# A change to a kernel

A Trainium2 kernel in raw Bass. Each change is traced through the code before it is run; then its result is given, and at the end why.

## The inputs

From the reference program:

~~~python
kernel_name = 'mk_prb_d1_jaxref_r4_de8ee5'
~~~

The reference program's inputs, by name, type and shape:

~~~text
L0_attn_X: float32 [8, 512, 256]
L0_attn_Wq: float32 [16, 256, 128]
L0_attn_bq: float32 [16, 128]
L0_attn_Wk: float32 [16, 256, 128]
L0_attn_bk: float32 [16, 128]
L0_attn_Wv: float32 [16, 256, 64]
L0_attn_bv: float32 [16, 64]
L0_attn_Wo: float32 [1024, 256]
L0_attn_bo: float32 [256]
L0_attn_gamma: float32 [256]
L0_attn_beta: float32 [256]
L0_attn_lam: float32 []
L0_ffn_switch_w: float32 [256, 8]
L0_ffn_switch_b: float32 [8]
L0_ffn_w1: float32 [8, 256, 1024]
L0_ffn_b1: float32 [8, 1024]
L0_ffn_w2: float32 [8, 1024, 256]
L0_ffn_b2: float32 [8, 256]
~~~

## The kernel

This version passes the check below. Parts that the changes do not touch are left out, as marked.

~~~python
from contextlib import ExitStack
import concourse.bass as bass
from concourse import mybir
F32 = mybir.dt.float32
F32R = mybir.dt.float32r
I32 = mybir.dt.int32
U32 = mybir.dt.uint32
ALU = mybir.AluOpType
ACT = mybir.ActivationFunctionType
AXX = mybir.AxisListType.X
P, LOG_P = 128, 7
B, S, E = 8, 512, 256
H, D = 16, 64
T = B * S
NT = T // P
KT = E // P
EPS = 1e-5
SCALE = float(D) ** -0.5
OUT_SCALE = 1.0 - 0.8
NE, F = 8, 1024
# ... lines 21 to 26 left out
FS = FFN_TILE // P
PAIRS = H // 2
QT = S // P
TPP = 2 * QT
ITERS = B * PAIRS // 2
WQK = KT * 2 * 2 * P
WPAIR = WQK + KT * 2 * D
C_ID, C_UP, C_T = 0, P, 2 * P
C_TOKEN = C_T + FFN_TILES
CONSTS = C_TOKEN + NT
WHOLE = PAIRS // 2
SC = SLOTS // P
M_HIGH, M_UNIT = P, P + 48
M_PAIR = M_UNIT + NT
MARKS = M_PAIR + NE * PAIR_TILES
def width(n):
    return FS if n < PAIR_TILES else 1
MOMENT_STEPS, RECIPROCAL_STEP = 9, 5
def moments_first(nc, step, stats, mom):
    v = nc.vector
    mean, dif, ve, rec = (mom[:, k, :] for k in (0, 2, 3, 4))
    v.tensor_tensor(mean, stats[:, :, 1], stats[:, :, 4], ALU.add)
    v.tensor_tensor(dif, stats[:, :, 1], stats[:, :, 4], ALU.subtract)
    step(v.tensor_tensor(ve, stats[:, :, 2], stats[:, :, 5], ALU.add))
    v.tensor_scalar(mean, mean, 0.5, None, ALU.mult)
    v.tensor_scalar(dif, dif, 0.5, None, ALU.mult)
    step(v.tensor_scalar(ve, ve, 1.0 / E, EPS, ALU.mult, ALU.add))
    step(v.tensor_tensor(dif, dif, dif, ALU.mult))
    step(v.tensor_tensor(ve, ve, dif, ALU.add))
    step(v.reciprocal(rec, ve))
def moments_second(nc, dve, step, mom, s_root, roots):
    v = nc.vector
    rstd, dif, ve, root = (mom[:, k, :] for k in (1, 2, 3, 5))
    dve.wait_ge(s_root, roots)
    step(v.tensor_tensor(dif, root, root, ALU.mult))
    step(v.tensor_tensor(dif, dif, ve, ALU.mult))
    step(v.tensor_scalar(dif, dif, -0.5, 1.5, ALU.mult, ALU.add))
    step(v.tensor_tensor(rstd, root, dif, ALU.mult))
GROUP = 2 * P
GROUPS = T // GROUP
PER_BATCH = S // GROUP
X_PAIRS, X_STEP = (3, 5), 3
MAGIC, NEWTON = 1597463007.0, 3
WARM = (12, 8)
LATER_STEPS = QT + 7 + 3 * NEWTON
EX = 3
WVC = 2 * P + NE
ROUTE_FROM = 452
ROUTE_OPS = (1,) * 8 + (0, 0, 2, 1) + (2,) * 8 + (1,) * 6 + (2,) * 2 + (1,) * 5
ONE_HOTS_FROM = 480
POOL_HOTS = 20
def front_stage(nc, ins, wp_d, xn_d, oW_d, oP_d, consts, slot_u, prob, tile_expert, token, ahead, s_ost):
    with ExitStack() as ctx:
        def sb(name, shape, dt=F32):
            return ctx.enter_context(nc.sbuf_tensor(name, shape, dt))
        def ps(name, shape):
            return ctx.enter_context(nc.psum_tensor(name, shape, F32))
        def sem(name):
            return ctx.enter_context(nc.semaphore(name))
        def then(first, second):
            with ExitStack() as early:
                was = [early.enter_context(nc.sbuf_tensor(*x)) for x in first]
            return was, [ctx.enter_context(nc.sbuf_tensor(*x)) for x in second]
        tne = [P, NT, NE]
# ... lines 91 to 96 stand in the diff
                for name, shape in (
                    ("xl_last", [P, KT, S]), ("ex_r", tne), ("oh", tne), ("inc", [P, NE, NT]), ("exc", [P, NE, NT]),
                    ("ones", [P, P]), ("col", [P, NT]), ("den", [P, NT]), ("line", [P, NT]), ("column", [P, NT]),
                    ("column_u", [P, NT]), ("high_hot", [P, NT, SC]), ("low_hot", [P, NT, P]),
                    ("marks", [P, MARKS]), ("plan", [P, 14 * NE])))
        sb("x_home", [P, 2, T])
        flat = exr[:, :, :].rearrange("p t e -> p (t e)")
        units_of = flat[:, 0:NE * NT].rearrange("p (e j) -> p e j", j=NT)
        pairs_of = flat[:, 0:NE * PAIR_TILES].rearrange("p (e j) -> p e j", j=PAIR_TILES)
        past = flat[:, 0:FFN_TILES * NE].rearrange("p (n e) -> p n e", e=NE)
        lg = sb("lg", tne)
        xh = [sb(f"xh{b}", [P, KT, S], F32R) for b in range(2)]
        w = [sb(f"w{j}", [P, 2, WQK], F32R) for j in range(2)]
        raw = [sb(f"raw{j}", [P, WQK]) for j in range(2)]
        wv_raw, wv = then([(f"wv_raw{a}", [P, 2, KT, WVC], F32) for a in range(2)],
                          [(f"wv{a}", [P, 2, KT, WVC], F32R) for a in range(2)])
        bias = sb("bias", [P, PAIRS, 4])
        bias_of = {"q": 0, "k": 2}
        bv = sb("bv", [P, PAIRS * P])
        lam = sb("lam", [P, 1])
        parts = {"q": [sb(f"q_parts{u}", [P, 2, S], F32R) for u in range(2)],
                 "k": [sb(f"k_parts{u}", [P, 2, S], F32R) for u in range(2)]}
        qs = [[sb(f"qs{j}{u}", [P, 2, S], F32R) for u in range(2)] for j in range(2)]
        ks = [[sb(f"ks{j}{u}", [P, 2, 2, S], F32R) for u in range(2)] for j in range(2)]
        v = [sb(f"v{a}", [P, QT, 2 * P]) for a in range(2)]
        stats = [sb(f"stats{i}", [P, QT, 6]) for i in range(2)]
        mom = [sb(f"mom{i}", [P, 8, QT]) for i in range(2)]
        ex = sb("e", [P, EX, 2, S])
        pm = sb("pm", [P, 4, S])
        oT = ahead.oT
        oT_whole = oT[:, 0, :, :].bitcast(F32)
        pT = [[sb(f"pT{j}{u}", [P, QT, S]) for u in range(2)] for j in range(2)]
        nmax = sb("nmax", [P, 2, 2])
        rsum, rrec = sb("rsum", [P, 4, 2]), sb("rrec", [P, 4, 2])
        sw, swb, weight = sb("sw", [P, KT, NE]), sb("swb", [P, NE]), sb("weight", [P, NE])
        units, pairs, pair_end, pair_stop, pair_base, less, singles, single_end, limit, single_at, shift = (
            plan[:, k * NE:(k + 1) * NE] for k in range(11))
        te_f = plan[:, 11 * NE:11 * NE + FFN_TILES]
        p_score = [ps(f"p_score{a}", [P, 2, S]) for a in range(2)]
        p_tr, p_pv = ps("p_tr", [P, QT, P]), ps("p_pv", [P, S])
        p_proj = [ps(f"p_proj{a}", [P, S]) for a in range(2)]
        pX = [(p_score[0][:, n, :] if n < PER_BATCH else p_pv[:, :]).rearrange("p (k s) -> p k s", s=GROUP)
              for n in range(PER_BATCH + 1)]
        p_token = p_proj[0][:, 0:SC]
        ahead.p_last = p_pv
        pC, pR = (p_proj[1][:, a * NT * NE:(a + 1) * NT * NE].rearrange("p (t e) -> p t e", e=NE) for a in range(2))
        s_const, s_sw, s_bias = sem("n_const"), sem("n_sw"), sem("n_bias")
        s_x = [sem(f"n_x{n}") for n in range(GROUPS)]
        s_xst, s_stat, s_m, s_root, s_xn = sem("n_xst"), sem("n_stat"), sem("n_mom"), sem("n_root"), sem("n_xn")
        s_xnd, s_later = sem("n_xnd"), sem("n_later")
        s_xtr, s_swhi, s_swlo = sem("n_xtr"), sem("n_swhi"), sem("n_swlo")
        s_raw, s_rawv = [sem(f"w_raw{a}") for a in range(2)], [sem(f"w_rawv{a}") for a in range(2)]
        s_wvhi, s_wvlo = sem("w_vhi"), sem("w_vlo")
        s_wqs = sem("w_qs")
        s_wqhi, s_wqlo, s_wst = sem("w_qhi"), sem("w_qlo"), [sem(f"w_st{j}") for j in range(2)]
        s_ones, s_slots, s_hot, s_table, s_token, s_hot_dve = (sem(f"r_{x}") for x in ("ones", "slots", "hot", "table", "token", "hot_dve"))
# ... lines 153 to 158 stand in the diff
        s_score, s_max, s_exp = sem("a_score"), sem("a_max"), sem("a_exp")
        s_rec, s_e2, s_comb = sem("a_rec"), sem("a_e2"), sem("a_comb")
        s_tr, s_pT, s_pv, s_ohi, s_o = sem("a_tr"), sem("a_pT"), sem("a_pv"), sem("a_ohi"), sem("a_o")
        s_lam, s_bq, s_bv = sem("a_lam"), sem("a_bq"), sem("a_bv")
        ident = consts[:, C_ID:C_ID + P]
        upper = consts[:, C_UP:C_UP + P]
        LAG = 4
        DUPS = 8
        NPAIRS = 2 * ITERS
        STEPS = NPAIRS * TPP
        SHIFTED, ONEHOT = 2, 8
        EXP_STEP, RANK_STEP, ONES_STEP = ROUTE_FROM + 2, ROUTE_FROM + 10, ROUTE_FROM - TPP
        RANK_PAIR = RANK_STEP // TPP
        ORDER = ("q0", "k0", "q1", "k1")
# ... lines 173 to 178 stand in the diff
        def low_hot_of(c):
            return low_hot[:, c, :]
        def batch_of(pair):
            return pair // PAIRS
        def whole(pair):
            return pair % PAIRS < WHOLE
        def parted(pair):
            return pair // PAIRS * (PAIRS - WHOLE) + pair % PAIRS - WHOLE + 1
        def one_hot(engine, c, s_done):
            engine.tensor_scalar(low_hot_of(c), marks[:, 0:P], line[:, c:c + 1], None, ALU.is_equal)
            engine.tensor_scalar(high_hot[:, c, :], marks[:, M_HIGH:M_HIGH + SC], column[:, c:c + 1],
                                 consts[:, C_TOKEN + c:C_TOKEN + c + 1], ALU.is_equal, ALU.mult).then_inc(s_done, 1)
        def weights(j, part, what, u, k):
            o = (0 if what == "q" else KT * 2 * P) + k * 2 * P + u * P
            return w[j][:, part, o:o + P]
        def x_part(batch, part, k, a, b):
            if part == 0:
                return xh[batch % 2][:, k, a:b]
            return xl[batch % 2][:, k, a:b]
        def wv_of(pair, part, of=wv):
# ... lines 199 to 204 stand in the diff
            own = bank_of(n, "v")
            if n == 0:
                return [(p_tr[:, :, :].rearrange("p k s -> p (k s)"), 0), (p_pv[:, :], 0)]
            return [(own[:, :], 0), (p_pv[:, :], 0)] if with_logits(n) else [(own[:, :], 0), (own[:, :], 2 * P)]
        def raw_x(n):
            a = n % PER_BATCH * GROUP
            return xn[:, :, a:a + GROUP]
        def bank_of_x(n):
            return pX[min(n, PER_BATCH)]
        def group_at(pair):
            if pair % PAIRS in X_PAIRS and batch_of(pair) + 1 < B:
                return PER_BATCH * (batch_of(pair) + 1) + X_PAIRS.index(pair % PAIRS)
            return None
        def normed(n):
            return 2 * n + 2 - PER_BATCH if n >= PER_BATCH else n + 1
        x_v = ins["x"].rearrange("(n s p) e -> n p s e", s=2, p=P)
        xn_v = xn_d.rearrange("(n s p) e -> n p s e", s=2, p=P)
        HALF = KT * 2 * P
        def spread_by(queue, u, what, pair, maps=range(2)):
            j = pair % 2
            src = parts[what][u]
            for m in maps:
# ... lines 227 to 234 stand in the diff
                                        a[:, :, :].bitcast(F32)).then_inc(s_dup[j][u], 16)
        block = ctx.enter_context(nc.Block())
        @block.sync
        def _(sp):
            def load_x(n):
                if n >= PER_BATCH and n % PER_BATCH == 0:
                    sp.wait_ge(s_xst, 16 * n)
                    sp.wait_ge(s_xtr, n)
                sp.dma_start(raw_x(n), x_v[n]).then_inc(s_x[n], 16)
            def load_raw(pair):
                if pair >= 2:
                    sp.wait_ge(s_wqlo, 2 * (pair - 2) + 2)
                sp.dma_start(raw[pair % 2][:, :], ins["w_attn"][pair, :, 0:WQK]).then_inc(s_raw[pair % 2], 16)
            def load_raw_v(pair):
                if pair >= 4:
                    sp.wait_ge(s_vp, 2 * (pair // 2 - 2) + 2)
                    sp.wait_ge(s_wst[pair % 2], 32 * ((pair - 4) // 2 + 1))
                sp.dma_start(wv_of(pair, 1, wv_raw),
                             ins["w_attn"][pair, :, WQK:WPAIR].rearrange("p (k d) -> p k d", d=P)
                             ).then_inc(s_rawv[pair % 2], 16)
            def store_w(pair):
                j = pair % 2
                sp.wait_ge(s_wvlo, pair + 1)
                sp.dma_start(wp_d[pair, :, :, WQK:WPAIR].rearrange("p a (k d) -> p a k d", d=P),
                             wv[pair // 2 % 2][:, :, :, j * P:(j + 1) * P].bitcast(F32)).then_inc(s_wst[j], 16)
                sp.wait_ge(s_wqlo, 2 * pair + 2)
                sp.dma_start(wp_d[pair, :, :, 0:WQK], w[j][:, :, :].bitcast(F32)).then_inc(s_wst[j], 16)
            def load_w(pair):
                j = pair % 2
                sp.wait_ge(s_proj, 4 * (pair - 2) + 4)
                if pair < PAIRS + 2:
                    sp.wait_ge(s_wst[j], 32 * (PAIRS // 2))
                sp.dma_start(w[j][:, :, :].bitcast(F32), wp_d[pair % PAIRS, :, :, 0:WQK]).then_inc(s_w[j], 16)
            def load_wv(it):
                a = it % 2
                sp.wait_ge(s_vp, 2 * (it - 2) + 2)
                for c in range(2):
                    if it < QT + 2:
                        sp.wait_ge(s_wst[c], 32 * (it - 1))
                    sp.dma_start(wv[a][:, :, :, c * P:(c + 1) * P].bitcast(F32),
                                 wp_d[(2 * it + c) % PAIRS, :, :, WQK:WPAIR].rearrange("p a (k d) -> p a k d", d=P)
                                 ).then_inc(s_wv[a], 16)
            def spread(u, what, pair):
                n = 4 * pair + 2 * u + (what == "k")
                sp.wait_ge(s_lo, n + 1)
                spread_by(sp, u, what, pair)
            def store_o(pair):
                batch = batch_of(pair)
                sp.wait_ge(s_o, pair + 1)
                h, a, b = pair % PAIRS, batch * PER_BATCH, (batch + 1) * PER_BATCH
                if whole(pair):
                    sp.dma_start(oW_d[:, a:b, h, :], oT_whole).then_inc(s_ost, 16)
                else:
                    sp.dma_start(oP_d[:, a:b, h - WHOLE, :, :], oT[:, :, :, :].bitcast(F32)).then_inc(s_ost, 16)
            load_x(0)
            load_x(1)
            sp.dma_start(consts[:, :], ins["consts"]).then_inc(s_const, 16)
            load_raw(0)
            sp.dma_start(bias[:, :, :], ins["attn_bias"]).then_inc(s_bias, 16)
            sp.dma_start(lam[:, :], ins["lam"]).then_inc(s_bias, 16)
            load_raw_v(0)
            load_raw(1)
            load_raw_v(1)
# ... lines 298 to 314 left out
            for pair in range(NPAIRS):
                if pair == NPAIRS - PAIRS:
# ... lines 317 to 320 left out
                if pair + 1 < NPAIRS:
# ... lines 322 to 329 left out
                if pair + 1 < NPAIRS:
# ... lines 331 to 335 left out
                if pair + 1 < NPAIRS:
                    spread(1, "k", pair + 1)
                if PAIRS <= pair + 3 < NPAIRS:
# ... lines 339 to 343 left out
            sp.wait_ge(s_proj, 4 * NPAIRS)
            sp.wait_ge(s_vp, NPAIRS)
# ... lines 346 to 351 left out
            store_o(NPAIRS - 2)
        @block.gpsimd
        def _(pool):
# ... lines 355 to 368 left out
            for e in range(NE):
                last_op = nc.gpsimd.memset(weight[:, e:e + 1], float(NE - e))
            last_op.then_inc(s_ones, 1)
# ... lines 372 to 388 left out
                nc.gpsimd.tensor_scalar(e2, e2, rrec[:, g % 4, 1:2], lam[:, 0:1], ALU.mult, ALU.mult).then_inc(s_e2, 1)
                if g == 4:
                    low_v(2)
                if st == 6 and pair + 3 < PAIRS:
                    low_v(pair + 3)
                if pair + 2 < PAIRS:
                    if st == 3:
                        low_qk(pair + 2, 0)
                    if st == 5:
                        low_qk(pair + 2, 1)
                if st == X_STEP and group_at(pair):
                    store_xn(group_at(pair))
                if g == ONES_STEP:
                    pool.wait_ge(s_proj, 4 * (pair + 1))
                    pool.wait_ge(s_xst, 16 * GROUPS)
                    nc.gpsimd.memset(ones[:, :], 1.0).then_inc(s_ones, 1)
                if 0 <= g - ONE_HOTS_FROM < POOL_HOTS:
                    if g == ONE_HOTS_FROM:
                        pool.wait_ge(s_slots, 1)
                        pool.wait_ge(s_marks, 16)
                    one_hot(nc.gpsimd, g - ONE_HOTS_FROM, s_hot)
                if g == STEPS - 4:
                    pool.wait_ge(s_token, 1)
                    pool.wait_ge(s_xst, 16 * GROUPS)
                    ahead.gather(pool, 0, 0)
                if g == STEPS - 3:
                    ahead.gather(pool, 0, 1)
            for s in range(FS):
                ahead.gather(pool, 1, s)
        @block.scalar
        def _(act):
            def high_v(pair):
                act.wait_ge(s_rawv[pair % 2], 16 * (pair // 2 + 1))
                nc.scalar.copy(wv_of(pair, 0), wv_of(pair, 1, wv_raw)).then_inc(s_wvhi, 1)
            def scale_q(pair):
                act.wait_ge(s_raw[pair % 2], 16 * (pair // 2 + 1))
                wq = raw[pair % 2][:, 0:HALF]
                nc.scalar.activation(wq, wq, ACT.Identity, scale=SCALE).then_inc(s_wqs, 1)
            def high_qk(pair, half):
                a, b = half * HALF, (half + 1) * HALF
                if half == 0:
                    act.wait_ge(s_wqs, pair + 1)
                    if pair >= 2:
                        act.wait_ge(s_proj, 4 * (pair - 2) + 4)
                        act.wait_ge(s_wst[pair % 2], 32 * (pair // 2))
                nc.scalar.copy(w[pair % 2][:, 0, a:b], raw[pair % 2][:, a:b]).then_inc(s_wqhi, 1)
            def root():
                act.wait_ge(s_m, RECIPROCAL_STEP)
                nc.scalar.activation(mom[0][:, 5, :], mom[0][:, 4, :], ACT.Sqrt).then_inc(s_root, 1)
            def normalise(n):
                act.wait_ge(s_m, MOMENT_STEPS + 1)
                tile = raw_x(n)[:, 0, :]
                nc.scalar.activation(tile, tile, ACT.Identity, bias=mom[0][:, 6, 2 * n:2 * n + 1],
                                     scale=mom[0][:, 1, 2 * n:2 * n + 1]).then_inc(s_xn, 1)
            def x_high(n):
                batch, c = n // PER_BATCH, n % PER_BATCH * GROUP
                act.wait_ge(s_xtr, n + 1)
                if batch >= 2:
                    act.wait_ge(s_proj, 4 * PAIRS * (batch - 1))
                    act.wait_ge(s_vp, PAIRS * (batch - 1))
                nc.scalar.copy(xh[batch % 2][:, :, c:c + GROUP], bank_of_x(n)).then_inc(s_xhi, 1)
            def high_part(pair, what):
                n = 4 * pair + ORDER.index(what)
                u, j = int(what[1]), pair % 2
# ... lines 453 to 458 stand in the diff
                nc.scalar.activation(parts[what[0]][u][:, 0, :], bank_of(pair, what)[:, :],
                                     ACT.Identity, bias=b).then_inc(s_hi, 1)
            def copy_pT(g):
                pair, st = g // TPP, g % TPP
                act.wait_ge(s_tr, g + 1)
                if st == 0 and pair >= 2:
                    act.wait_ge(s_pv, pair - 1)
                qt = st % QT
                nc.scalar.copy(pT[pair % 2][st // QT][:, :, qt * P:(qt + 1) * P], p_tr[:, :, :]).then_inc(s_pT, 1)
            def copy_o(pair):
                act.wait_ge(s_pv, pair + 1)
                if pair >= 1:
                    act.wait_ge(s_ost, 16 * pair)
                if whole(pair):
                    nc.scalar.copy(oT_whole, p_pv[:, :].rearrange("p (g s) -> p g s", s=GROUP)).then_inc(s_o, 1)
                else:
                    nc.scalar.copy(oT[:, :, 0, :], p_pv[:, :].rearrange("p (g s) -> p g s", s=GROUP)).then_inc(s_ohi, 1)
            root()
            for n in range(PER_BATCH):
                normalise(n)
            scale_q(0)
            high_qk(0, 0)
            for n in range(PER_BATCH):
                x_high(n)
            high_qk(0, 1)
            high_v(0)
            high_part(0, "q0")
            high_part(0, "k0")
            act.wait_ge(s_lo, 2)
            spread_by(act, 0, "k", 0, (0,))
            act.wait_ge(s_sw, 16)
            nc.scalar.copy(wv[0][:, 0, :, 2 * P:WVC], sw[:, :, :]).then_inc(s_swhi, 1)
            high_part(0, "q1")
            high_part(0, "k1")
            high_v(1)
            scale_q(1)
            high_qk(1, 0)
            high_qk(1, 1)
            for g in range(STEPS):
                pair, st = g // TPP, g % TPP
                if st == 2 and pair >= 2:
                    copy_o(pair - 2)
                what = AT_STEP.get(st - 1)
                if what and pair + 1 < NPAIRS:
                    high_part(pair + 1, what)
                if st == X_STEP + 1 and group_at(pair):
                    x_high(group_at(pair))
                if g >= LAG:
                    copy_pT(g - LAG)
                for m in range(2):
                    act.wait_ge(s_max, g + 1)
                    if m == 0 and g >= EX:
                        act.wait_ge(s_comb, g - EX + 1)
                    nc.scalar.activation(ex[:, g % EX, m, :], p_score[g % 2][:, m, :], ACT.Exp,
                                         bias=nmax[:, g % 2, m:m + 1],
                                         accum_out=rsum[:, g % 4, m:m + 1]).then_inc(s_exp, 1)
                if g == EXP_STEP:
                    act.wait_ge(s_rd, SHIFTED)
                    nc.scalar.activation(exr[:, :, :], lg[:, :, :], ACT.Exp).then_inc(s_re, 1)
                if g == 3:
                    high_v(2)
                if st == 5 and pair + 3 < PAIRS:
                    high_v(pair + 3)
# ... lines 522 to 541 left out
            copy_o(NPAIRS - 2)
# ... lines 543 to 550 left out
        def _(dve):
# ... lines 552 to 631 left out
            def routing():
# ... lines 633 to 669 left out
                for e in range(NE):
                    last_op = vec.tensor_tensor_scan(inc[:, e, :], ones[:, 0:NT], cnt[:, e, :], 0.0,
                                                     ALU.mult, ALU.add)
                step(last_op)
# ... lines 674 to 785 left out
            def add_bv(n):
# ... lines 787 to 790 left out
                rows = bv[:, 2 * P * (it % QT):2 * P * (it % QT + 1)]
                banks = v_banks(n)
                if not with_logits(n):
                    vec.tensor_tensor(v[it % 2][:, 2 * half:2 * half + 2, :],
                                      banks[0][0].rearrange("p (t d) -> p t d", d=2 * P),
                                      rows.unsqueeze(1).to_broadcast([P, 2, 2 * P]), ALU.add).then_inc(s_v, 1)
                    return
                for s, (bank, o) in enumerate(banks):
                    t = n // PAIRS * QT + 2 * half + s
                    vec.tensor_tensor(lg[:, t, :], bank[:, 2 * P:WVC], swb[:, :], ALU.add).then_inc(s_lg, 1)
                    last_op = vec.tensor_tensor(v[it % 2][:, 2 * half + s, :], bank[:, 0:2 * P], rows, ALU.add)
                last_op.then_inc(s_v, 1)
# ... lines 803 to 829 left out
            for g in range(STEPS):
# ... lines 831 to 834 left out
                vec.tensor_reduce(nmax[:, g % 2, :], p_score[g % 2][:, :, :], AXX, ALU.max,
# ... lines 836 to 839 left out
                if what and pair + 1 < NPAIRS:
# ... lines 841 to 846 left out
                if st == V_STEP + 1 and pair + 1 < NPAIRS:
# ... lines 848 to 883 left out
            low_o(NPAIRS - 2)
# ... lines 885 to 889 left out
        def _(pe):
            def transpose_x(n):
# ... lines 892 to 896 left out
                for k in range(KT):
                    for s in range(2):
                        last_op = nc.tensor.transpose(bank_of_x(n)[:, k, s * P:(s + 1) * P],
                                                      raw_x(n)[:, s, k * P:(k + 1) * P], ident)
                last_op.then_inc(s_xtr, 1)
# ... lines 902 to 904 left out
                for _ in range(count):
                    nc.tensor.transpose(p_tr[:, 0, :], ident, ident)
            def ranks():
                pe.wait_ge(s_ones, 2)
                pe.wait_ge(s_lo, 4 * (RANK_PAIR + 1) + 3)
                pe.wait_ge(s_rd, ONEHOT)
                nc.tensor.matmul(pR, upper, oh[:, :, :], start=True, stop=True)
                nc.tensor.matmul(pC, ones[:, :], oh[:, :, :], start=True, stop=True).then_inc(s_rank, 1)
            def project(pair, what):
                n = 4 * pair + ORDER.index(what)
                j, u, batch = pair % 2, int(what[1]), batch_of(pair)
                bank = bank_of(pair, what)
                if what == "q0":
                    if pair >= 1:
                        pe.wait_ge(s_lo, 4 * pair - 1)
                    if pair == RANK_PAIR + 2:
                        pe.wait_ge(s_rd, ONEHOT + 3)
                    if pair < PAIRS:
                        pe.wait_ge(s_wqlo, 2 * pair + 1)
                    else:
                        pe.wait_ge(s_w[j], 16 * ((pair - PAIRS) // 2 + 1))
                    pe.wait_ge(s_xlo, PER_BATCH * (batch + 1))
                elif what == "k0":
                    if pair >= 1:
                        pe.wait_ge(s_lo, 4 * pair)
                    if pair < PAIRS:
                        pe.wait_ge(s_wqlo, 2 * pair + 2)
                elif what == "q1":
                    pe.wait_ge(s_lo, 4 * pair + 2)
                elif pair >= 1:
                    pe.wait_ge(s_v, pair + 1)
                else:
                    pe.wait_ge(s_lo, 1)
                for k in range(KT):
                    for c, (a, b) in enumerate(((0, 0), (0, 1), (1, 0))):
                        last_op = nc.tensor.matmul(bank[:, :], weights(j, a, what[0], u, k), x_part(batch, b, k, 0, S),
                                                   start=(k == 0 and c == 0), stop=(k == KT - 1 and c == 2))
                last_op.then_inc(s_proj, 1)
            def values(n):
                it, half = n // 2, n % 2
                batch, columns = batch_of(2 * it), WVC if with_logits(n) else 2 * P
                if n >= 1:
                    pe.wait_ge(s_lo, 4 * n + 1)
                    pe.wait_ge(s_v, n)
                if with_logits(n) and n >= 3:
                    pe.wait_ge(s_o, n - 2)
                if it < QT:
                    pe.wait_ge(s_wvlo, 2 * it + 2)
                    pe.wait_ge(s_swlo, 1)
                else:
                    pe.wait_ge(s_wv[it % 2], 32 * ((it - QT) // 2 + 1))
                pe.wait_ge(s_xlo, PER_BATCH * (batch + 1))
                for s, (bank, o) in enumerate(v_banks(n)):
                    c = (2 * half + s) * P
                    for k in range(KT):
                        for i, (a, b) in enumerate(((0, 0), (0, 1), (1, 0))):
                            last_op = nc.tensor.matmul(bank[:, o:o + columns], x_part(batch, a, k, c, c + P),
                                                       wv[it % 2][:, b, k, 0:columns],
                                                       start=(k == 0 and i == 0), stop=(k == KT - 1 and i == 2))
                last_op.then_inc(s_vp, 1)
            def scores(g):
                pair, st = g // TPP, g % TPP
                j, u, qt = pair % 2, st // QT, st % QT
                if qt == 0:
# ... lines 969 to 979 stand in the diff
                if g == 0:
                    pe.wait_ge(s_v, 1)
                if g >= 1:
                    pe.wait_ge(s_pT, g)
                for k in range(QT):
                    last_op = nc.tensor.transpose(p_tr[:, k, :], pm[:, g % 4, k * P:(k + 1) * P], ident)
                last_op.then_inc(s_tr, 1)
            def times_v(pair, key_tiles):
                j, it = pair % 2, pair // 2
                if key_tiles[0] == 0:
                    pe.wait_ge(s_pT, (pair + 1) * TPP)
                    pe.wait_ge(s_v, 2 * it + 2)
                    if pair + 2 < NPAIRS and with_logits(pair + 2):
                        pe.wait_ge(s_v, pair + 3)
                    if pair >= 1:
                        pe.wait_ge(s_o, pair)
                    if group_at(pair + 1):
                        pe.wait_ge(s_xlo, group_at(pair + 1) + 1)
                for k in key_tiles:
                    for u in range(2):
                        c = j * P + u * D
                        last_op = nc.tensor.matmul(p_pv[u * D:(u + 1) * D, :], v[it % 2][:, k, c:c + D],
                                                   pT[j][u][:, k, :], start=(k == 0), stop=(k == QT - 1))
                if key_tiles[-1] == QT - 1:
                    last_op.then_inc(ahead.s_last_pv if pair == NPAIRS - 1 else s_pv, 1)
            def find_tokens(quarter):
                if quarter == 0:
                    pe.wait_ge(s_lo, 4 * NPAIRS)
                    pe.wait_ge(s_v, NPAIRS)
                    pe.wait_ge(s_hot, POOL_HOTS)
                    pe.wait_ge(s_hot_dve, NT - POOL_HOTS)
                for c in range(NT // 4 * quarter, NT // 4 * (quarter + 1)):
                    last_op = nc.tensor.matmul(p_token, low_hot_of(c), high_hot[:, c, :],
                                               start=(c == 0), stop=(c == NT - 1))
                if quarter == 3:
                    last_op.then_inc(s_table, 1)
            def first_transposes():
                pe.wait_ge(s_token, 1)
                pe.wait_ge(ahead.landed["xs"][0], 16 * FS)
                for k in range(KT):
                    for s in range(FS):
                        last_op = nc.tensor.transpose(ahead.p_x[0][:, k, s * P:(s + 1) * P],
                                                      ahead.tiles["xs"][0][s][:, k * P:(k + 1) * P], ident)
                last_op.then_inc(ahead.s_tr, 1)
            pe.wait_ge(s_const, 16)
            keep_warm(WARM[0])
            for n in range(PER_BATCH):
                transpose_x(n)
            keep_warm(WARM[1])
            for what in ORDER:
                project(0, what)
            for g in range(STEPS):
                pair, st = g // TPP, g % TPP
                scores(g)
                if g >= LAG:
                    transposes(g - LAG)
                if st == PV_FIRST and 1 <= pair < NPAIRS - 1:
                    times_v(pair - 1, (0, 1))
                if st == PV_LAST and pair >= 2:
                    times_v(pair - 2, (2, 3))
                if pair == NPAIRS - 1 and st in FIND_AT:
                    find_tokens(FIND_AT.index(st))
                if g == RANK_STEP:
                    ranks()
                if st in AT_STEP and pair + 1 < NPAIRS:
# ... lines 1045 to 1047 left out
                if st == V_STEP and pair + 1 < NPAIRS:
# ... lines 1049 to 1052 left out
            times_v(NPAIRS - 2, (0, 1))
            transposes(STEPS - 3)
            times_v(NPAIRS - 2, (2, 3))
# ... lines 1056 to 1058 left out
            times_v(NPAIRS - 1, range(QT))
class Ahead:
    def __init__(self, nc, ins, xn_d, tile_expert, token, oT, warm, sem):
        sems = {k: [sem(f"f_{k}{j}") for j in range(2)] for k in ("xs", "w1", "w2", "b1", "b2")}
        self.oT, self.warm = oT, warm
        self.s_tr, self.s_xhi, self.s_xlo = sem("f_tr"), sem("f_xhi"), sem("f_xlo")
        self.s_w1hi, self.s_w1lo = sem("f_w1hi"), sem("f_w1lo")
        self.s_last_pv, self.s_last_hi, self.s_last_lo = sem("a_last_pv"), sem("a_last_hi"), sem("a_last_lo")
# ... lines 1067 to 1069 left out
        with ExitStack() as early:
            def two(name, shape, dt=F32):
                return [early.enter_context(nc.sbuf_tensor(f"{name}_{j}", shape, dt)) for j in range(2)]
# ... lines 1073 to 1078 left out
        with ExitStack() as early:
            for bank in range(6):
                early.enter_context(nc.psum_tensor(f"bank{bank}", [P, S], F32))
            self.p_x = [early.enter_context(nc.psum_tensor(f"p_x{j}", [P, KT, FFN_TILE], F32)) for j in range(2)]
    def expert(self, sp, n):
        return sp.value_load(self.tile_expert[0:1, bass.ds(n, 1)], min_val=0, max_val=NE - 1)
    def load(self, sp, j, name, e):
        dst, src = self.tiles[name][j], self.ins[name][bass.ds(e, 1)]
        if len(dst.shape) == 3:
            sp.dma_start(dst[:, :, :], src.rearrange("a p k f -> (a p) k f")).then_inc(self.landed[name][j], 16)
        else:
            sp.dma_start(dst[:, :], src.rearrange("a p f -> (a p) f")).then_inc(self.landed[name][j], 16)
# ... lines 1091 to 1096 left out
def ffn_and_output_stage(nc, ins, ys_d, oW_d, oP_d, consts, tile_expert, slot_u, prob, ahead, s_oT, out):
    with ExitStack() as ctx:
        def sb(name, shape, dt=F32):
            return ctx.enter_context(nc.sbuf_tensor(name, shape, dt))
        def ps(name, shape):
            return ctx.enter_context(nc.psum_tensor(name, shape, F32))
        def sem(name):
            return ctx.enter_context(nc.semaphore(name))
# ... lines 1105 to 1111 left out
        def then(first, second):
            with ExitStack() as early:
                was = [early.enter_context(nc.sbuf_tensor(*x)) for x in first]
            return was, [ctx.enter_context(nc.sbuf_tensor(*x)) for x in second]
# ... lines 1116 to 1118 left out
        of = [sb(f"of{c}", [P, WHOLE, G]) for c in range(2)]
# ... lines 1120 to 1132 left out
        rows, bo_rows, bop = sb("rows", [P, 3, E]), sb("bo_rows", [P, E]), sb("bop", [P, E], F32R)
        ones, ones_r = sb("out_ones", [P, P]), sb("ones_r", [P, P], F32R)
        gamma, beta = rows[:, 1, :], rows[:, 2, :]
# ... lines 1136 to 1145 left out
        def sems(name):
            return [sem(f"{name}{j}") for j in range(2)]
        s_xs, s_w1, s_w2, s_b1, s_b2 = (ahead.landed[k] for k in ("xs", "w1", "w2", "b1", "b2"))
        s_st = sems("f_st")
        s_wo, s_rows_in, s_ones, s_scaled = sem("o_wo"), sem("o_rows"), sem("o_ones"), sem("o_scaled")
        s_wohi, s_wolo, s_bo = sem("o_wohi"), sem("o_wolo"), sem("o_bo")
        s_mean, s_centred = sem("o_mean"), sem("o_centred")
        s_op, s_of = [sem(f"o_op{c}") for c in range(OPS)], [sem(f"o_of{c}") for c in range(2)]
        s_ohi, s_olo = sem("o_hi"), sem("o_lo")
        s_x, s_ff, s_ost = ([sem(f"o_{w}{r}") for r in range(R)] for w in ("x", "ff", "st"))
        s_oy, s_sq, s_d, s_root = sem("o_y"), sem("o_sq"), sem("o_d"), sem("o_root")
        s_xb, s_base, s_t, s_out = sem("o_xb"), sem("o_base"), sem("o_t"), sem("o_out")
        s_h, s_gelu, s_y, s_yb = sem("f_h"), sem("f_gelu"), sem("f_y"), sem("f_yb")
        s_tr, s_xhi, s_xlo, s_w1hi, s_w1lo = ahead.s_tr, ahead.s_xhi, ahead.s_xlo, ahead.s_w1hi, ahead.s_w1lo
        s_hhi, s_hlo = sem("f_hhi"), sem("f_hlo")
        s_w2hi, s_w2lo, s_w2lo_dve = sem("f_w2hi"), sem("f_w2lo"), sem("f_w2lo_dve")
        s_w2hi_rest, s_w2lo_half, s_w1hi_act = sem("f_w2hi_rest"), sem("f_w2lo_half"), sem("f_w1hi_act")
# ... lines 1163 to 1217 left out
        block = ctx.enter_context(nc.Block())
        @block.sync
        def _(sp):
# ... lines 1221 to 1266 left out
            def first_of_output():
                sp.dma_start(wo[:, :, :], ins["wo"]).then_inc(s_wo, 16)
                sp.dma_start(rows[:, :, :], ins["out_rows"]).then_inc(s_rows_in, 16)
# ... lines 1270 to 1343 left out
        def _(act):
# ... lines 1345 to 1385 left out
            def output_weights(n):
                if n == WO_FROM + 4:
                    act.wait_ge(s_centred, 3)
                    nc.scalar.copy(wop[:, 0, :, :], wo[:, :, :]).then_inc(s_wohi, 1)
                    nc.scalar.copy(bop[:, :], rows[:, 0, :]).then_inc(s_wohi, 1)
# ... lines 1391 to 1415 left out
            for i, groups in enumerate(OUT_TURNS):
                for k, n in enumerate(groups):
# ... lines 1418 to 1423 left out
        def _(dve):
# ... lines 1425 to 1454 left out
            def body(t):
# ... lines 1456 to 1467 left out
                early = t.half_follows()
                if early:
# ... lines 1470 to 1472 left out
                for g in range(HG):
# ... lines 1474 to 1481 left out
                    if t.has(1) and not t.first() and not t.second():
                        if g < KT and not early:
# ... lines 1484 to 1499 left out
            def output_weights(n):
                half = PAIRS // 2
                if n == WO_FROM:
                    dve.wait_ge(s_rows_in, 16)
                    v.tensor_scalar(rows[:, 1:3, :], rows[:, 1:3, :], OUT_SCALE, None, ALU.mult).then_inc(s_scaled, 1)
                    dve.wait_ge(s_wo, 16)
                    v.tensor_reduce(wo_mean[:, 0:half], wo[:, 0:half, :], AXX, ALU.add).then_inc(s_mean, 1)
                    v.tensor_reduce(bo_mean[:, :], rows[:, 0, :], AXX, ALU.add).then_inc(s_mean, 1)
                elif n == WO_FROM + 1:
# ... lines 1509 to 1513 left out
                    v.tensor_scalar(rows[:, 0, :], rows[:, 0, :], bo_mean[:, 0:1], None, ALU.subtract
# ... lines 1515 to 1520 left out
                elif n in (WO_FROM + 5, WO_FROM + 6):
                    a = half * (n - WO_FROM - 5)
                    if a == 0:
# ... lines 1524 to 1526 left out
                        v.tensor_tensor(bo_rows[BO_LOW:BO_LOW + 1, :], rows[BO_LOW:BO_LOW + 1, 0, :],
# ... lines 1528 to 1563 left out
            for i, groups in enumerate(OUT_TURNS):
# ... lines 1565 to 1593 left out
                for k, n in enumerate(groups):
                    result(n, m, k)
        @block.tensor
        def _(pe):
            def transposes(n, j, half, fresh, fs):
# ... lines 1599 to 1601 left out
                for k in range(KT):
                    for s in range(fs):
                        last_op = nc.tensor.transpose(p_x[j][:, k, s * P:(s + 1) * P],
                                                      xs[j][s][:, k * P:(k + 1) * P], ident)
                last_op.then_inc(s_tr, 1)
            def hidden(t):
# ... lines 1608 to 1610 left out
                for g in range(HG):
                    if t.after(1) or g >= 2:
                        pe.wait_ge(s_gelu, (n * HG + g - 1) * 2)
                    for f in range(2 * g, 2 * g + 2):
                        for k in range(KT):
                            for c, (a, b) in enumerate(THREE):
                                last_op = nc.tensor.matmul(
# ... lines 1618 to 1620 left out
                    last_op.then_inc(s_h, 1)
                    if g == X_AT and t.x_in_middle():
                        transposes(n + 1, 1 - j, t.half_next, t.first(), t.fs_next)
            def outputs(n, j, fresh, fs, last=False):
# ... lines 1625 to 1631 left out
                for s in range(fs):
                    for f in range(FT):
                        if last and f == HALF_F:
                            pe.wait_ge(s_w2lo_dve, 1)
                        for c, (a, b) in enumerate(THREE):
                            last_op = nc.tensor.matmul(
                                p_y[j][:, s, :], hp[j][:, a, f, s * P:(s + 1) * P], w2p[j][:, b, f, :],
                                start=(f == 0 and c == 0), stop=(f == FT - 1 and c == 2))
                last_op.then_inc(s_y, 1)
# ... lines 1641 to 1650 left out
            for n in range(GROUPS):
# ... lines 1652 to 1654 left out
                for s in range(2):
                    nc.tensor.matmul(p_o[r][:, s, :], ones_r[:, :], bop[:, :], start=True, stop=False)
                    for k in range(PAIRS - 1, -1, -1):
# ... lines 1658 to 1661 left out
                        for i, (e, f) in enumerate(THREE):
                            last_op = nc.tensor.matmul(
                                p_o[r][:, s, :], op[c][:, k, e, s * P:(s + 1) * P], wop[:, f, k, :],
                                start=False, stop=(k == 0 and i == 2))
                last_op.then_inc(s_oy, 1)
def build(nc, ins, out):
# ... lines 1668 to 1672 left out
    with ExitStack() as ctx:
        def sb(name, shape, dt=F32):
            return ctx.enter_context(nc.sbuf_tensor(name, shape, dt))
# ... lines 1676 to 1680 left out
        s_oT = ctx.enter_context(nc.semaphore("a_ost"))
        ahead = Ahead(nc, ins, xn_d, tile_expert, token, oT, warm, lambda name: ctx.enter_context(nc.semaphore(name)))
        front_stage(nc, ins, wp_d, xn_d, oW_d, oP_d, consts, slot_u, prob, tile_expert, token, ahead, s_oT)
        ffn_and_output_stage(nc, ins, ys_d, oW_d, oP_d, consts, tile_expert, slot_u, prob, ahead, s_oT, out)
def kernel(L0_attn_X, L0_attn_Wq, L0_attn_bq, L0_attn_Wk, L0_attn_bk, L0_attn_Wv, L0_attn_bv, L0_attn_Wo,
# ... lines 1686 to 1705 left out
    arrays = {
# ... lines 1707 to 1711 left out
        "w_attn": np.concatenate([by_pair(L0_attn_Wq, 2 * D), by_pair(L0_attn_Wk, 2 * D),
                                  by_pair(L0_attn_Wv, D)], axis=2),
        "attn_bias": np.concatenate([a(L0_attn_bq).T.reshape(P, PAIRS, 2), a(L0_attn_bk).T.reshape(P, PAIRS, 2)],
                                    axis=2),
        "bv": wide(a(L0_attn_bv).reshape(H * D)),
# ... lines 1717 to 1726 left out
    ins = {k: nc.dram_tensor("in_" + k, x.shape, F32, kind="ExternalInput").ap() for k, x in arrays.items()}
# ... lines 1728 to 1731 left out
~~~

## The check

Each version is built for the chip and then run in the instruction-level simulator with its race detector on. The run must end, and the outputs must be finite and agree with the reference within bounds. A version can fail by a data race, a semaphore race, a deadlock, NaN or inf, wrong values, a read of memory that it has not written, or a refusal by the build. The simulator fills memory that was never written with NaN and refuses most reads of bytes that still belong to an earlier tile.

## Change 1, to the kernel above

~~~diff
--- before.py
+++ after.py
@@ -91,6 +91,8 @@
         with ExitStack() as early:
             xl = [early.enter_context(nc.sbuf_tensor(f"xl{b}", [P, KT, S], F32R)) for b in (1, 0)][::-1]
             xn = early.enter_context(nc.sbuf_tensor("xn", [P, 2, S], F32))
+            q_low = [[early.enter_context(nc.sbuf_tensor(f"q_low{j}{u}", [P, P], F32R)) for u in range(2)]
+                     for j in range(2)]
         with ExitStack() as early:
             _, exr, oh, inc, exc, ones, col, den, line, column, column_u, high_hot, low_hot, marks, plan = (
                 early.enter_context(nc.sbuf_tensor(name, shape, U32 if name == "column_u" else F32))
@@ -153,6 +155,7 @@
         s_marks = sem("r_marks")
         s_lg, s_rd, s_re, s_rank, s_route = sem("r_lg"), sem("r_dve"), sem("r_exp"), sem("r_rank"), sem("r_route")
         s_w, s_wv = [sem(f"a_w{j}") for j in range(2)], [sem(f"a_wv{a}") for a in range(2)]
+        s_low = [[sem(f"a_low{j}{u}") for u in range(2)] for j in range(2)]
         s_dup = [[sem(f"a_dup{j}{u}") for u in range(2)] for j in range(2)]
         s_xhi, s_xlo = sem("a_xhi"), sem("a_xlo")
         s_proj, s_hi, s_lo, s_vp, s_v = sem("a_proj"), sem("a_hi"), sem("a_lo"), sem("a_vp"), sem("a_v")
@@ -173,6 +176,8 @@
         AT_STEP = {0: "q0", 2: "k0", 4: "q1", 6: "k1"}
         V_STEP = 3
         PV_FIRST, PV_LAST = 5, 1
+        BY_ROWS, TERMS = (PV_LAST + 1, PV_FIRST + 1), ((0, 0), (0, 1), (1, 0))
+        ROWS_AT = BY_ROWS[0] * P
         FIND_AT = (0, 2, 3, 4)
         def bank_of(pair, what):
             return p_proj[(5 * pair + ("q0", "k0", "v", "q1", "k1").index(what)) % 2]
@@ -199,6 +204,8 @@
             return of[pair // 2 % 2][:, part, :, pair % 2 * P:(pair % 2 + 1) * P]
         def unit_of(pair):
             return (0, 1) if pair == 0 else (pair + 1,) if pair + 1 < NPAIRS else ()
+        def by_rows(pair):
+            return pair < NPAIRS - PAIRS - 1
         def with_logits(n):
             return n // 2 % QT == 0
         def v_banks(n):
@@ -227,8 +234,12 @@
                 a = src[m * D:(m + 1) * D]
                 if what == "q":
                     for part in range(2):
-                        queue.dma_start(qs[j][u][part * D:(part + 1) * D, m, :].bitcast(F32),
+                        half = part if m == 0 else 1 - part
+                        queue.dma_start(qs[j][u][half * D:(half + 1) * D, m, :].bitcast(F32),
                                         a[:, part, :].bitcast(F32)).then_inc(s_dup[j][u], 16)
+                    if m == 1 and by_rows(pair):
+                        queue.dma_start(q_low[j][u][:, :].bitcast(F32), src[:, 1, ROWS_AT:ROWS_AT + P].bitcast(F32)
+                                        ).then_inc(s_low[j][u], 16)
                 else:
                     for half in range(2):
                         queue.dma_start(ks[j][u][half * D:(half + 1) * D, m, :, :].bitcast(F32),
@@ -453,6 +464,8 @@
                 act.wait_ge(s_proj, n + 1)
                 if pair >= 1:
                     act.wait_ge(s_dup[1 - j][u], 16 * DUPS * ((pair - 1) // 2 + 1))
+                    if what[0] == "q" and by_rows(pair - 1):
+                        act.wait_ge(s_low[1 - j][u], 16 * ((pair - 1) // 2 + 1))
                 if n == 0:
                     act.wait_ge(s_bq, 1)
                 b = bias[:, pair % PAIRS, bias_of[what[0]] + u:bias_of[what[0]] + u + 1]
@@ -969,11 +982,20 @@
                     pe.wait_ge(s_dup[j][u], 16 * DUPS * (pair // 2 + 1))
                 if g >= 2:
                     pe.wait_ge(s_exp, 2 * g - 2)
-                for m in range(2):
-                    for part in range(2):
-                        last_op = nc.tensor.matmul(p_score[g % 2][:, m, :],
-                                                   qs[j][u][:, m, qt * P:(qt + 1) * P], ks[j][u][:, m, part, :],
-                                                   start=(part == 0), stop=(part == 1))
+                if st in BY_ROWS and by_rows(pair):
+                    pe.wait_ge(s_low[j][u], 16 * (pair // 2 + 1))
+                    for i, (a, b) in enumerate(TERMS):
+                        for m in range(2):
+                            rows = slice(m * D, (m + 1) * D)
+                            q = q_low[j][u][rows, :] if a else qs[j][u][rows, m, qt * P:(qt + 1) * P]
+                            last_op = nc.tensor.matmul(p_score[g % 2][:, m, :], q, ks[j][u][rows, m, b, :],
+                                                       start=(i == 0), stop=(i == 2))
+                else:
+                    for m in range(2):
+                        for part in range(2):
+                            last_op = nc.tensor.matmul(p_score[g % 2][:, m, :],
+                                                       qs[j][u][:, m, qt * P:(qt + 1) * P], ks[j][u][:, m, part, :],
+                                                       start=(part == 0), stop=(part == 1))
                 last_op.then_inc(s_score, 1)
             def transposes(g):
                 pe.wait_ge(s_comb, g + 1)
~~~

### Trace

1. Hunks in order.
 - Hunk 1: `q_low[j][u]`, four `[P, P]` F32R tensors, allocated in the first `early` stack behind `xl` and `xn`.
 - Hunk 2: four semaphores `s_low[j][u]`.
 - Hunk 3: `BY_ROWS = (2, 6)`, `TERMS`, `ROWS_AT = 256`.
 - Hunk 4: `by_rows(pair)`, true for pair < 55.
 - Hunk 5: in `spread_by`, the q halves swap for m=1, and one more DMA fills `q_low` and raises `s_low`.
 - Hunk 6: `high_part` gains a wait on `s_low`.
 - Hunk 7: `scores` gets a second form at st 2 and 6, with 64-row matmuls.

2. Where does `q_low` lie? The `early` stacks free their space, so offsets count from the base of `x_home`, which then holds 2*4096*4 = 32768 bytes.
 - `xl1` is 0..4096, `xl0` 4096..8192, `xn` 8192..12288, and `q_low` 12288..14336. It stays inside `x_home`, so nothing that this stage allocates after `x_home` moves or overlaps it.
 - The second `early` stack shares the bytes. `xl_last` is 0..4096, `exr`, `oh`, `inc`, `exc` reach 8192, `ones` 8704, and five 128-byte tensors reach 9344. `high_hot` starts at 9344 with 128*SC bytes.
 - SC is not printed; `M_UNIT = P + 48` suggests at most 48. For 40 it ends at 14464. So `high_hot`, and for a smaller SC the start of `low_hot`, share bytes with `q_low`. `marks` lies behind 16384 bytes of `low_hot`, beyond 25 KB, clear of `q_low`.

3. Are those sharers in use while `q_low` lives? ITERS is 32, NPAIRS 64, TPP 8, STEPS 512. The last reader is pair 54 at st 6, g = 438. The last writer is pair 54's spread, which that read waits for.
 - GpSimd's one-hots run from `ONE_HOTS_FROM` = 480. The DVE ones need `line` and `column`, which follow from the rank matmuls at g = 462; their exact lines are left out.
 - At g the DVE reduces `p_score`, filled by score matmul g, and PE matmuls complete in program order, as the Trainium skill's TensorE page states. A DVE instruction past step 462 therefore follows the read at 438. GpSimd's `e2` at 480 uses the exponentials of that step, behind the same scores. The `ones` memset at 444 ends at 8704 and never reaches `q_low`.
 - The tiles of `Ahead` may share this region as well. The printed gathers come from g = 508 on, behind a wait on `s_token`; the weight loads index by `tile_expert`, a routing result. Both fall after 438.

4. Does the swap of halves leave the ordinary form right? For m=0, `half = part`: rows 0-63 are high, 64-127 low. For m=1, `half = 1 - part`: part 0 goes to rows 64-127, part 1 to rows 0-63. `ks[:, m, part, :]` carries the same 64 rows of k in both halves. The full matmul sums (high + low) against k, whichever half holds which. The product is unchanged.

5. Does the row form pick matching operands? For m=0, rows 0-63 of `qs[.., 0, ..]` are high. For m=1, rows 64-127 of `qs[.., 1, ..]` are high, thanks to the swap. `q_low` copies `src[:, 1, 256:384]` across all 128 partitions, so rows m*64 onward hold map m's low part.
 - At st 2, u=0 and qt=2; at st 6, u=1 and qt=2. Both need columns 256..383, exactly `ROWS_AT`. The terms are high·high, high·low and low·high. Only low·low drops, a second-order term; the same three-term form serves the projections. Routing logits come from x, not from these scores.

6. Can the two row tiles collide in PSUM? The skill warns that different row tiles writing one bank at once raise a collision. `p_score[g % 2]` is `[P, 2, 512]` fp32, 4 KiB, two banks. Rows 0-63 write only the m=0 bank and rows 64-127 only the m=1 bank, through all three terms. Accumulation flags: each bank gets its own start at i=0 and stop at i=2, with no other group in that bank. The interleaving clears nobody's bits.
 - Bank reuse at g waits `s_exp` for 2g-2, so both exponentials of g-2 are done. `s_score` sits on the last m=1 matmul; the m=0 one before it completes earlier.

7. Operand legality: the stationary is `[64, 128]`, the moving `[64, 512]`, both start at the same partition 0 or 64, both F32R. Row tiles may start at those partitions, and 512 columns fill one bank. The `q_low` DMA is a bitcast F32 to F32 copy, so it casts nothing and is fit for HWDGE.

8. Semaphore counts. Each q spread covers m=1 once, so `s_low[j][u]` rises by 16 per pair of that parity. Pair 0 waits 16, pair 2 waits 32, pair 54 waits 16*28. ACT's partial call `spread_by(act, 0, "k", 0, (0,))` is for k and adds nothing. `s_dup` stays at 4 q plus 4 k = 8 DMAs, matching `DUPS`. Some spread calls are left out.
 - Two DMAs in flight on one semaphore? Pair+2's copy needs `s_lo`, which needs `high_part(pair + 2)`. ACT has by then run `high_part(pair + 1, "q"+u)`, which waits for pair's full count. Only one is ever in flight.

9. Overwrites. Pair+2's `q_low` DMA follows projection pair+2, which PE issues in pair+1's steps, after every score of pair; in-order completion closes this. For `parts["q"][u][:, 1, :]`, the source of the new DMA, the next low write must subtract the new high part. That high part is produced after the added `s_low` wait, whose index `1 - j` and count `(pair - 1)//2 + 1` fit. For pair 56, `by_rows(55)` is false, and no DMA was issued.

10. Could the added waits cycle? The DMA sits in the same spread as `s_dup`, behind `s_lo` alone, and both PE and ACT already wait for that spread. Pair 1's `high_part` at g = 1 needs pair 0's spread, which does not depend on pair 1.

11. Weighing. The printed lines close the counts, the halves, the banks and the lifetimes. The riskiest new access is `q_low` in the bytes of `high_hot`; `by_rows` stops it at g = 438, well before the one-hots. The 64-row F32R matmul leaves a small risk at the build. The forecast is that the version passes.

Verdict before the run: it passes the check (chance of passing: 88 in 100).

### Result

The version passed the check. It also gave the right result on a Trainium2 chip.

## Why change 1 passed

A near version failed with a data race:

~~~text
PsumBankConflict: PSUM bank conflict (core 0): PE WRITE(p_score0) and the earlier PE WRITE(p_score0) both use PSUM bank 1, partitions 0-31, and nothing orders them: the earlier instruction is PE instruction #82 and engine PE is only synchronized with PE instructions through #56. PSUM collision: two Tensor Engine matmuls from different row tiles (stationary operands at SBUF partitions 64 and 0, tiling mode 64x128) write the same PSUM bank quadrant (partitions 0-127 and 0-127) without ordering. The PE array runs different row tiles of one tiling mode concurrently; on trn2 this is NRT error 1004 (PSUM_COLLISION) at 4 or more fp32 columns per matmul and silently wrong sums at 1-2 columns.
[cut]
~~~

From that version to this one (the hunks that bear on the fault; 4 others are left out):

~~~diff
--- before.py
+++ after.py
@@ -92,4 +92,6 @@
             xl = [early.enter_context(nc.sbuf_tensor(f"xl{b}", [P, KT, S], F32R)) for b in (1, 0)][::-1]
             xn = early.enter_context(nc.sbuf_tensor("xn", [P, 2, S], F32))
+            q_low = [[early.enter_context(nc.sbuf_tensor(f"q_low{j}{u}", [P, P], F32R)) for u in range(2)]
+                     for j in range(2)]
         with ExitStack() as early:
             _, exr, oh, inc, exc, ones, col, den, line, column, column_u, high_hot, low_hot, marks, plan = (
@@ -232,4 +238,7 @@
                         queue.dma_start(qs[j][u][half * D:(half + 1) * D, m, :].bitcast(F32),
                                         a[:, part, :].bitcast(F32)).then_inc(s_dup[j][u], 16)
+                    if m == 1 and by_rows(pair):
+                        queue.dma_start(q_low[j][u][:, :].bitcast(F32), src[:, 1, ROWS_AT:ROWS_AT + P].bitcast(F32)
+                                        ).then_inc(s_low[j][u], 16)
                 else:
                     for half in range(2):
@@ -972,10 +983,12 @@
                 if g >= 2:
                     pe.wait_ge(s_exp, 2 * g - 2)
-                if st in BY_ROWS:
+                if st in BY_ROWS and by_rows(pair):
+                    pe.wait_ge(s_low[j][u], 16 * (pair // 2 + 1))
                     for i, (a, b) in enumerate(TERMS):
-                        for half in range(2):
-                            m, rows = half if a == 0 else 1 - half, slice(half * D, (half + 1) * D)
-                            last_op = nc.tensor.matmul(p_score[g % 2][:, m, :], qs[j][u][rows, m, qt * P:(qt + 1) * P],
-                                                       ks[j][u][rows, m, b, :], start=(i == 0), stop=(i == 2))
+                        for m in range(2):
+                            rows = slice(m * D, (m + 1) * D)
+                            q = q_low[j][u][rows, :] if a else qs[j][u][rows, m, qt * P:(qt + 1) * P]
+                            last_op = nc.tensor.matmul(p_score[g % 2][:, m, :], q, ks[j][u][rows, m, b, :],
+                                                       start=(i == 0), stop=(i == 2))
                 else:
                     for m in range(2):
~~~

The easiest place to break is the third score term, low q against high k, because in `qs` each map's low part lies on the other map's 64 rows.

The near version read the low part from `qs`, where map 1's low half lies on rows 0-63. Its `m, rows = half if a == 0 else 1 - half, ...` therefore made row tile 0 write map 1's bank, just after row tile 64 had written it in term (0, 1). The message says this: `p_score0`, bank 1, stationary operands at partitions 64 and 0, nothing ordering them. The exact pair is likely those two terms.

The rule comes from the Trainium skill's PSUM page and the message: different row tiles must not write one bank at the same time.

In this version `rows = slice(m * D, (m + 1) * D)` ties each row tile to one map, hence one bank, in all three terms. `q_low` makes that possible. It copies `src[:, 1, ROWS_AT:ROWS_AT + P]` with partitions unchanged, so map 1's low part is on rows 64-127.

`pe.wait_ge(s_low[j][u], 16 * (pair // 2 + 1))` orders the copy before the read, and ACT's `s_low` wait protects its source. This version also ran correctly on a chip; the near version on a chip: not run.

The trace in hindsight. The forecast was right. Step 6 decided it: rows 0-63 write only the m=0 bank and rows 64-127 only the m=1 bank. Step 5 showed that the operands allow this. Recounted: `q_low` ends at byte 14336, the last row-form step is 54*8 + 6 = 438, and pair 54 waits for 16*28. The pass settles step 11's doubt about the 64-row F32R matmul. Step 2 assumed a value for SC, which is not printed. Step 3 rested partly on left-out DVE and `Ahead` lines, and step 8 on left-out spread calls; the pass is consistent with them but does not show those lines.

To carry over. When a full-height matmul is split into 64-row ones, list for every accumulation term which row tile writes which PSUM bank. Two row tiles of one tiling mode must not reach the same PSUM bank quadrant without ordering, even within one accumulation group.
